# State-space mixing, masked cross-attention and feed-forward, each with layer norm

A Trainium2 kernel in raw Bass, and a series of changes to it. Each change is traced through the code, then its result is given.

The kernel takes 4096 tokens as 32 tiles of 128, two tiles to a group, and each engine runs its own queue over `SLOTS`, with the stages of a tile spread over neighbouring slots. PE writes its products into PSUM banks that `Banks.take` hands out in rotation, after a wait for the release by the bank's previous holder; `y` has a bank of its own in `banks_y`. For each half h = 2 * n + u of a tile, ACT writes the decay factors into `E`, Pool masks them, DVE multiplies them by the products of `gmat`, and PE reads the result in `y`. SBUF buffers such as `xT`, `Xt` and `E` are rings indexed modulo their slot count. Counting semaphores order all of this, and `Waits` emits a wait only when its count is above zero and above every count of that semaphore already awaited on that engine.

## The inputs

The reference program's inputs, by name, type and shape:

~~~text
x: float32 [4, 1024, 256]
ctx_1024: float32 [4, 77, 256]
mask_BxS2_bk0: bool [4, 77]
L0_attn_W_logA: float32 [16, 1, 16]
L0_attn_b_logA: float32 [16, 1]
L0_attn_W_XBC: float32 [16, 144, 16]
L0_attn_b_XBC: float32 [16, 144]
L0_attn_W_gate: float32 [16, 16, 16]
L0_attn_b_gate: float32 [16, 16]
L0_attn_W_out: float32 [256, 256]
L0_attn_b_out: float32 [256]
L0_xattn_q_w: float32 [256, 256]
L0_xattn_q_b: float32 [256]
L0_xattn_kv_w: float32 [256, 512]
L0_xattn_kv_b: float32 [512]
L0_xattn_proj_w: float32 [256, 256]
L0_xattn_proj_b: float32 [256]
L0_ffn_W1: float32 [256, 1024]
L0_ffn_b1: float32 [1024]
L0_ffn_W2: float32 [1024, 256]
L0_ffn_b2: float32 [256]
~~~

## The kernel

This version passes the check below. Parts that the changes do not touch are left out, as marked.

~~~python
from contextlib import ExitStack
import numpy as np
import concourse.bass as bass
from concourse import mybir
F = mybir.dt.float32
R = mybir.dt.float32r
U8 = mybir.dt.uint8
ALU = mybir.AluOpType
ACT = mybir.ActivationFunctionType
AX = mybir.AxisListType.X
B, T, D, H, CH, NS, S = 4, 1024, 256, 16, 16, 64, 77
NT = B * T // 128
GT = 2
NG = NT // GT
TPB = T // 128
WT = 162
NEG = -1.0e30
EPS = 1e-5
SCALE = 0.25
HS = H * S
NBLK = 10
GW = 128 * GT
DMA = 16
KD = 10
SLOTS = range(-2, NT + 7)
def blk_rows(m):
    return min(128, HS - 128 * m)
# ... lines 28 to 35 left out
PV = list(pv_blocks())
def v_blocks():
    for j, (p, m, _, _) in enumerate(PV):
        for h in (2 * p, 2 * p + 1):
            r0, r1 = max(S * h, 128 * m), min(S * h + S, 128 * m + blk_rows(m))
            if r0 < r1:
                yield j, m, h, r0, r1
V_STACKS = len(list(v_blocks()))
def is_tile(n):
    return 0 <= n < NT
def is_group(g):
    return 0 <= g < NG
def first(n):
    return n % TPB == 0
def final(n):
    return n % TPB == TPB - 1
def not_first(n):
    return n - n // TPB if n >= 0 else 0
def not_final(n):
    return n + 1 - (n + 1) // TPB if n >= 0 else 0
def cols(n):
    return slice(128 * (n % GT), 128 * (n % GT) + 128)
def halves(ap):
    return ap.rearrange("p (a b) -> p a b", a=2)
class Waits:
    def __init__(self, eng):
        self.eng, self.passed = eng, {}
    def wait_ge(self, sem, val):
        if val > self.passed.get(sem.name, 0):
            self.passed[sem.name] = val
            self.eng.wait_ge(sem, val)
class Banks:
    def __init__(self, banks):
        self.banks, self.n, self.over = banks, 0, [None] * len(banks)
    def take(self, pe, sem, val):
        k = self.n % len(self.banks)
        self.n += 1
        if self.over[k]:
            pe.wait_ge(*self.over[k])
        self.over[k] = (sem, val)
        return self.banks[k]
def build(nc, a, out):
    ctx = ExitStack()
    with ctx:
        def sb(name, shape, dt=F):
            return ctx.enter_context(nc.sbuf_tensor(name, shape, dt))
        def sem(name):
            return ctx.enter_context(nc.semaphore("s_" + name))
        psum = [ctx.enter_context(nc.psum_tensor(f"bank{i}", [128, 512], F)) for i in range(8)]
        banks, banks_y = Banks(psum[0:7]), Banks(psum[7:8])
        wtok = sb("wtok", [128, 2, WT])
        wbc = sb("wbc", [128, 2, 2, 128])
        bbc = sb("bbc", [128, 2, 8])
        tokb = sb("tokb", [128, 2 * WT], R)
        onesr = sb("onesr", [128, 128], R)
        negb = sb("negb", [128, 1])
        negl = sb("negl", [128, 1])
        wg = sb("wg", [128, 2, 128])
        gbc = sb("gbc", [128, 2])
        ident = sb("ident", [128, 128])
        tri = sb("tri", [128, 128])
        ind = sb("ind", [128, 2, 128], R)
# ... lines 98 to 113 left out
        vb = sb("vb", [128, B, len(PV), 32])
        valid = sb("valid", [S, B])
        nval = sb("nval", [S, B])
        mcol = sb("mcol", [S, B], U8)
        xT = sb("xT", [128, 3, 2, GW])
        Bc = sb("Bc", [128, 2, 8, GW])
        Cc = sb("Cc", [128, 2, 8, GW])
        Bt = sb("Bt", [128, 3, 1024])
        Xt = sb("Xt", [128, 4, 8, 48])
        la = sb("la", [128, 2, 128])
        DL = sb("DL", [128, 2, 128], R)
        RB = sb("RB", [128, 2, 512], R)
        E = sb("E", [128, 3, 2, 4, 128])
        ec = sb("ec", [128, 2, 256])
        Xd = sb("Xd", [128, 2, 256])
        St = sb("St", [128, 2, 2, 4, 32])
        ST = sb("ST", [128, 2, 128])
        yT = sb("yT", [128, 2, 256])
        xr = sb("xr", [128, 2, 256])
        x1 = sb("x1", [128, 4, 256])
        tT = sb("tT", [128, 2, 256])
        qT = sb("qT", [128, 2, 2, 128])
        P = sb("P", [128, 2, HS])
        PT = sb("PT", [128, NBLK, 128])
        oT = sb("oT", [128, 2, 256])
        x2 = sb("x2", [128, 5, 256])
        uh = sb("uh", [128, 2, GW], R)
        ul = sb("ul", [128, 2, GW], R)
        hT = sb("hT", [128, 8, GW])
        res = sb("res", [128, 2, 256])
        mx = sb("mx", [128, 2, 16])
# ... lines 145 to 155 left out
        vt = x2[0:S, :, :].rearrange("p a b -> p (a b)")[:, 0:B * 256].rearrange("p (b h c) -> p b h c", b=B, h=H)
        ld_x, ld_tok, ld_bc, ld_cst, ld_gate, ld_rb = (
            [sem(f"ld_xT{i}") for i in range(3)], sem("ld_tok"), sem("ld_bc"), sem("ld_cst"), sem("ld_gate"), sem("ld_rb"))
        ld_w, ld_w1, ld_b, ld_kv, ld_xr = sem("ld_w"), sem("ld_w1"), sem("ld_b"), sem("ld_kv"), (sem("ld_xr0"), sem("ld_xr1"))
# ... lines 160 to 189 left out
        def _(eng):
            pe = Waits(eng)
            def tok(n):
                if not is_tile(n):
                    return
                g = n // GT
                for q in range(4):
                    b_tok[n, q] = banks.take(pe, la_cp, 4 * n + q + 1)
                pe.wait_ge(ones, 1)
                pe.wait_ge(tokb_lo, 1)
                for q in range(4):
                    r = slice(32 * q, 32 * q + 2)
                    eng.matmul(b_tok[n, q][:, 0:2 * WT], onesr[r, :], tokb[r, :], start=True, stop=False)
                pe.wait_ge(ld_tok, 3 * DMA)
                pe.wait_ge(ld_x[g % 3], DMA * (g // 3 + 1))
                for h in range(2):
                    for q in range(4):
                        r = slice(32 * q, 32 * q + 32)
                        i = eng.matmul(b_tok[n, q][:, WT * h:WT * h + WT], xT[r, g % 3, h, cols(n)], wtok[r, h, :],
                                       start=False, stop=h == 1)
                        if h == 1:
                            i.then_inc(tok_mm, 1)
            def bc(g, kind):
# ... lines 213 to 217 left out
                pe.wait_ge(ld_bc, 2 * DMA)
                pe.wait_ge(ld_x[g % 3], DMA * (g // 3 + 1))
                for h in range(2):
                    for q in range(4):
# ... lines 222 to 226 left out
            def gate(n):
                if not is_tile(n):
                    return
                g = n // GT
                bk = b_gate[n] = banks.take(pe, y_gate, n + 1)
                pe.wait_ge(ld_gate, 3 * DMA)
                for h in range(2):
                    i = eng.matmul(bk[:, 128 * h:128 * h + 128], wg[:, h, :], xT[:, g % 3, h, cols(n)],
                                   start=True, stop=True)
                i.then_inc(gate_mm, 1)
            def cum(n):
                if not is_tile(n):
                    return
                bk = b_cum[n] = banks.take(pe, cum_lo, n + 1)
                pe.wait_ge(ld_cst, 3 * DMA)
                pe.wait_ge(la_cp, 4 * n + 4)
                eng.matmul(bk[:, 0:128], la[:, n % 2, :], tri[:, :], start=True, stop=True).then_inc(cum_mm, 1)
            def ecum(n):
                if not is_tile(n) or first(n):
# ... lines 246 to 249 left out
                for h in range(2):
                    i = eng.matmul(bk[:, 128 * h:128 * h + 128], ind[:, h, :], DL[:, n % 2, :], start=True, stop=True)
                i.then_inc(ec_mm, 1)
            def diff(n, u):
                if not is_tile(n):
                    return
                for r in range(2):
                    b_diff[n, u, r] = banks.take(pe, decay_exp, 4 * n + 2 * u + r + 1)
                pe.wait_ge(cum_lo, n + 1)
                pe.wait_ge(cum_rows[n % 2], 4 * DMA * (n // 2 + 1))
                for r in range(2):
                    k = slice(32 * (2 * u + r), 32 * (2 * u + r) + KD)
                    eng.matmul(b_diff[n, u, r][:, :], DL[k, n % 2, :], RB[k, n % 2, :],
                               start=True, stop=True).then_inc(diff_mm, 1)
            def gmat(n, u):
                if not is_tile(n):
                    return
                g = n // GT
                for r in range(2):
                    b_g[n, u, r] = banks.take(pe, ag, 4 * n + 2 * u + r + 1)
                pe.wait_ge(bc_silu, 16 * (g + 1))
                for q in range(4):
                    for r in range(2):
                        k = slice(64 * r, 64 * r + 64)
                        i = eng.matmul(b_g[n, u, r][:, 128 * q:128 * q + 128], Bc[k, g % 2, 2 * q + u, cols(n)],
                                       Cc[k, g % 2, 2 * q + u, cols(n)], start=True, stop=True)
                        if q == 3:
                            i.then_inc(g_mm, 1)
            def y(n, u):
                if not is_tile(n):
                    return
                if u == 0:
                    b_y[n] = banks_y.take(pe, y_sum, n + 1)
                    pe.wait_ge(tok_silu, 4 * n + 4)
                for r in range(2):
                    pe.wait_ge(ag, 4 * n + 2 * u + r + 1)
                    for q in range(4):
                        i = eng.matmul(b_y[n][32 * q:32 * q + 32, 128 * u:128 * u + 128],
                                       Xt[:, n % 4, 2 * q + u, 16 * r:16 * r + 32], E[:, (2 * n + u) % 3, r, q, :],
                                       start=u == 0 and r == 0, stop=r == 1, skip_group_check=True)
                i.then_inc(y_mm, 1)
            def inter(n):
                if not is_tile(n) or first(n):
                    return
                g = n // GT
                bk = b_inter[n] = banks.take(pe, y_dec, not_first(n))
                pe.wait_ge(bc_silu, 16 * (g + 1))
                pe.wait_ge(state_T, 2 * not_final(n - 1))
                for h in range(2):
                    for q in range(4):
                        i = eng.matmul(bk[32 * q:32 * q + 32, 128 * h:128 * h + 128], St[:, (n - 1) % 2, h, q, :],
                                       Cc[:, g % 2, 2 * q + h, cols(n)], start=True, stop=True, skip_group_check=True)
                i.then_inc(inter_mm, 1)
            def state_in(n):
                if not is_tile(n) or final(n):
                    return
                bk = b_state[n] = banks.take(pe, state, not_final(n))
                pe.wait_ge(tokb_silu, 4 * n + 4)
                pe.wait_ge(xd, 2 * not_final(n))
                for h in range(2):
                    for q in range(4):
                        p = 2 * q + h
                        i = eng.matmul(bk[32 * q:32 * q + 32, 128 * h:128 * h + 128], Xd[:, n % 2, 32 * p:32 * p + 32],
                                       Bt[:, n % 3, 128 * p:128 * p + 128], start=True, stop=True, skip_group_check=True)
                i.then_inc(state_mm, 1)
            def state_turn(n):
                if not is_tile(n) or final(n):
                    return
                bk = b_sT[n] = banks.take(pe, state_T, 2 * not_final(n))
                pe.wait_ge(state, not_final(n))
                for h in range(2):
                    i = eng.transpose(bk[:, 128 * h:128 * h + 128], ST[:, h, :], ident[:, :])
                i.then_inc(sT_mm, 1)
# ... lines 323 to 332 left out
            def x1_turn(n):
                if not is_tile(n):
                    return
                bk = b_x1T[n] = banks.take(pe, x1T, n + 1)
                pe.wait_ge(ln_out[0], n + 1)
                for k in range(2):
                    i = eng.transpose(bk[:, 128 * k:128 * k + 128], x1[:, n % 4, 128 * k:128 * k + 128], ident[:, :])
                i.then_inc(x1T_pe, 1)
# ... lines 341 to 350 left out
            def score(n):
                if not is_tile(n):
                    return
                for q in range(4):
                    b_s[n, q] = banks.take(pe, s_sub, 4 * n + q + 1)
                pe.wait_ge(mask_row, B)
                for q in range(4):
                    eng.matmul(b_s[n, q][:, 0:4 * S], onesr[32 * q:32 * q + 1, :], mr[32 * q:32 * q + 1, n // TPB, :],
                               start=True, stop=False)
                pe.wait_ge(k_diag, 4)
                pe.wait_ge(q_T, 2 * n + 2)
                for h in range(2):
                    for q in range(4):
                        r = slice(32 * q, 32 * q + 32)
                        i = eng.matmul(b_s[n, q][:, 2 * S * h:2 * S * h + 2 * S], qT[r, n % 2, h, :],
                                       kbd[r, n // TPB, h, :, :].rearrange("p r s -> p (r s)"), start=False, stop=h == 1)
                        if h == 1:
                            i.then_inc(s_mm, 1)
# ... lines 369 to 380 left out
            def pv(n):
                if not is_tile(n):
                    return
                bk = b_pv[n] = banks.take(pe, o_T, n + 1)
                pe.wait_ge(v_stack, V_STACKS * DMA)
                pe.wait_ge(pT_act, 2 * n + 2)
                pe.wait_ge(pT_dve, n + 1)
                for j, (p, m, begin, end) in enumerate(PV):
                    w, q, h = blk_rows(m), p // 2, p % 2
                    i = eng.matmul(bk[32 * q:32 * q + 32, 128 * h:128 * h + 128], vb[0:w, n // TPB, j, :], PT[0:w, m, :],
                                   start=begin and h == 0, stop=end, skip_group_check=True)
                i.then_inc(pv_mm, 1)
# ... lines 393 to 419 left out
            def ffn2(n):
                if not is_tile(n):
                    return
                bk = b_ffn2[n] = banks.take(pe, ln_add[2], n + 1)
                for m in range(8):
                    pe.wait_ge(relu, 8 * (n // GT) + m + 1)
                    i = eng.matmul(bk[:, 0:256], hT[:, m, cols(n)], w2[:, m, :], start=m == 0, stop=m == 7)
                i.then_inc(ffn2_mm, 1)
            def keys_values():
                bk = b_kv["n"] = banks.take(pe, v_norm, 2)
                pe.wait_ge(kv_one, 1)
                pe.wait_ge(kv_valid, 1)
                eng.matmul(bk[0:S, 0:B], one_s, valid[:, :], start=True, stop=True).then_inc(n_valid, 1)
                pe.wait_ge(ld_kv, 7 * DMA)
                for m in range(2):
                    bk = b_kv["k", m] = banks.take(pe, k_diag, 2 * m + 2)
                    for k in range(2):
                        i = eng.matmul(bk[:, 0:B * S], kvw[:, k, 128 * m:128 * m + 128], ctxT[:, k, :],
                                       start=k == 0, stop=k == 1)
                    i.then_inc(k_mm, 1)
                for b in range(B):
                    bk = b_kv["v", b] = banks.take(pe, v_bias, b + 1)
                    for k in range(2):
                        i = eng.matmul(bk[0:S, 0:256], ctxT[:, k, b * S:(b + 1) * S], kvw[:, k, 256:512],
                                       start=k == 0, stop=k == 1)
                    i.then_inc(v_mm, 1)
            for t in SLOTS:
                odd = t % 2
                diff(t, 1)
                tok(t + 2)
                gmat(t, 0)
                y(t - 1, 1)
                inter(t)
                gate(t - 1)
                x1_turn(t - 2)
                if odd:
                    x2_turn(t - 5)
                    x2_turn(t - 4)
                    ffn2(t - 7)
                else:
                    ffn1((t - 6) // 2, range(0, 3))
                bc((t + 2) // 2, odd)
                query(t - 2)
                cum(t + 2)
                out_proj(t - 1)
                p_turn(t - 3)
                if not odd:
                    ffn1((t - 6) // 2, range(3, 6))
                if t == 0:
                    keys_values()
                diff(t + 1, 0)
                score(t - 2)
                gmat(t, 1)
                y(t, 0)
                state_in(t)
                pv(t - 3)
                state_turn(t)
                ecum(t + 1)
                if odd:
                    ffn2(t - 6)
                else:
                    ffn1((t - 6) // 2, range(6, 8))
                attn_proj(t - 3)
        @block.scalar
        def _(eng):
            act = Waits(eng)
            def tok(n):
                if not is_tile(n):
                    return
                act.wait_ge(x_zero, 1)
                act.wait_ge(state_mm, not_final(n - 3))
                act.wait_ge(y_mm, 2 * (n - 3))
                act.wait_ge(xd, 2 * not_final(n - 4))
                for q in range(4):
                    v = b_tok[n, q][:, 0:2 * WT].rearrange("p (a c) -> p a c", c=WT)
                    act.wait_ge(tok_mm, 4 * n + q + 1)
                    eng.activation(Bt[:, n % 3, 256 * q:256 * q + 256].rearrange("p (a c) -> p a c", c=128),
                                   v[:, :, 0:128], ACT.Silu).then_inc(tokb_silu, 1)
                    eng.activation(Xt[:, n % 4, 2 * q:2 * q + 2, :].rearrange("p a (k c) -> p a k c", c=16)[:, :, 0:3:2, :],
                                   v[:, :, 128:160].rearrange("p a (r c) -> p a r c", c=16),
                                   ACT.Silu).then_inc(tok_silu, 1)
            def bc(g, kind):
                if not is_group(g):
                    return
                k, dst = 2 * g + kind, (Cc if kind else Bc)
                act.wait_ge(ld_bc, 2 * DMA)
                act.wait_ge(g_mm, 4 * GT * (g - 1))
                act.wait_ge(inter_mm, not_first(GT * (g - 1) - 1))
                for q in range(4):
                    act.wait_ge(bc_mm, 4 * k + q + 1)
                    for h in range(2):
                        p = 2 * q + h
                        eng.activation(dst[:, g % 2, p, :], b_bc[k, q][:, GW * h:GW * h + GW], ACT.Silu,
                                       bias=bbc[:, kind, p:p + 1]).then_inc(bc_silu, 1)
            def cum_top(n):
                if not is_tile(n):
                    return
                act.wait_ge(diff_mm, 4 * (n - 1))
                act.wait_ge(ec_mm, not_first(n - 2))
                act.wait_ge(cum_mm, n + 1)
                eng.copy(DL[:, n % 2, :], b_cum[n][:, 0:128]).then_inc(cum_hi, 1)
            def ecum(n):
                if not is_tile(n) or first(n):
                    return
                act.wait_ge(y_dec, not_first(n - 2))
                act.wait_ge(state, not_final(n - 2))
                act.wait_ge(ec_mm, not_first(n))
                eng.activation(ec[:, n % 2, :], b_ec[n][:, 0:256], ACT.Exp).then_inc(ec_exp, 1)
            def exp_diff(n, u):
                if not is_tile(n):
                    return
                h = 2 * n + u
                act.wait_ge(rb_init, 2)
                act.wait_ge(ind_r, 1)
                act.wait_ge(y_mm, h - 2)
                for r in range(2):
                    act.wait_ge(diff_mm, 2 * h + r + 1)
                    eng.activation(E[:, h % 3, r, :, :], b_diff[n, u, r][:, :].rearrange("p (h t) -> p h t", h=4),
                                   ACT.Exp).then_inc(decay_exp, 1)
            def state_turn(n):
                if not is_tile(n) or final(n):
                    return
                act.wait_ge(s_zero, 1)
                act.wait_ge(inter_mm, not_first(n - 1))
                act.wait_ge(sT_mm, not_final(n))
                for r in range(2):
                    k, c = slice(64 * r, 64 * r + 64), slice(16 * r, 16 * r + 16)
                    eng.copy(St[k, n % 2, :, :, c],
                             b_sT[n][k, 0:256].rearrange("p (a q c) -> p a q c", a=2, c=32)[:, :, :, c]).then_inc(state_T, 1)
            def x1_turn(n):
                if not is_tile(n):
                    return
                act.wait_ge(q_mm, n - 1)
                act.wait_ge(x1T_pe, n + 1)
                eng.copy(tT[:, n % 2, :], b_x1T[n][:, 0:256]).then_inc(x1T, 1)
# ... lines 555 to 563 left out
            def p_soft(n):
                if not is_tile(n):
                    return
                act.wait_ge(s_sub, 4 * n + 4)
                eng.activation(P[:, n % 2, :], P[:, n % 2, :], ACT.Exp, scale=SCALE).then_inc(p_exp, 1)
# ... lines 569 to 579 left out
            def o_turn(n):
                if not is_tile(n):
                    return
                act.wait_ge(proj_mm, n - 1)
                act.wait_ge(pv_mm, n + 1)
                eng.copy(oT[:, n % 2, :], b_pv[n][:, 0:256]).then_inc(o_T, 1)
            def u_top(n):
                if not is_tile(n):
                    return
                act.wait_ge(ffn1_mm, 8 * (n // GT))
                act.wait_ge(x2T_pe, n + 1)
                eng.copy(uh[:, :, cols(n)], halves(b_x2T[n][:, 0:256])).then_inc(u_hi, 1)
            def hidden(g, ms):
# ... lines 593 to 596 left out
                for m in ms:
                    act.wait_ge(ffn1_mm, 8 * g + m + 1)
                    eng.activation(hT[:, m, :], b_ffn1[g, m][:, 0:GW], ACT.Relu, bias=b1c[:, m:m + 1]).then_inc(relu, 1)
            for t in SLOTS:
                odd = t % 2
# ... lines 602 to 623 left out
        def _(eng):
            dve = Waits(eng)
            def start():
                eng.memset(onesr[:, :].bitcast(F), 1.0).then_inc(ones, 1)
                dve.wait_ge(ld_tok, 3 * DMA)
                eng.tensor_copy(tokb[:, :], tokraw).then_inc(tokb_hi, 1)
                dve.wait_ge(tokb_hi, 1)
                eng.scalar_tensor_tensor(out=tokb[:, :], in0=tokb[:, :].bitcast(F), scalar=negb[:, 0:1], in1=tokraw,
                                         op0=ALU.mult, op1=ALU.add).then_inc(tokb_lo, 1)
                eng.memset(Xt[:, :, :, :], 0.0).then_inc(x_zero, 1)
            def start_rows():
                dve.wait_ge(ld_rb, 2 * DMA)
                for i in range(2):
                    eng.tensor_copy(RB[:, i, :], rbraw).then_inc(rb_init, 1)
                eng.tensor_copy(ind[:, :, :], indraw).then_inc(ind_r, 1)
            def start_w1():
                dve.wait_ge(ld_w1, DMA)
                for k in range(2):
                    eng.tensor_copy(w1h[:, k, :], w1raw[:, k, :]).then_inc(w1_hi, 1)
                    dve.wait_ge(w1_hi, k + 1)
                    eng.tensor_tensor(w1l[:, k, :], w1raw[:, k, :], w1h[:, k, :].bitcast(F),
                                      ALU.subtract).then_inc(w1_lo, 1)
            def start_mask():
                eng.memset(one_s, 1.0).then_inc(kv_one, 1)
                dve.wait_ge(ld_kv, 7 * DMA)
                eng.tensor_scalar(valid[:, :], mcol[:, :], -1.0, 1.0, ALU.mult, ALU.add).then_inc(kv_valid, 1)
                for b in range(B):
                    eng.tensor_scalar(mr[:, b, :].rearrange("p (h s) -> p h s", s=S),
                                      mrow[:, b * S:(b + 1) * S].unsqueeze(1).to_broadcast([128, 4, S]), NEG, None,
                                      ALU.mult).then_inc(mask_row, 1)
            def keys_values():
                bk = b_kv["n"]
                dve.wait_ge(n_valid, 1)
                eng.reciprocal(nval[:, :], bk[0:S, 0:B]).then_inc(v_norm, 1)
                dve.wait_ge(v_norm, 1)
                eng.tensor_tensor(nval[:, :], bk[0:S, 0:B], nval[:, :], ALU.mult).then_inc(v_norm, 1)
                dve.wait_ge(v_norm, 2)
                eng.tensor_tensor(valid[:, :], valid[:, :], nval[:, :], ALU.mult).then_inc(v_norm, 1)
                for m in range(2):
                    dve.wait_ge(k_mm, m + 1)
                    for r in range(2):
                        eng.tensor_scalar(kbd[:, :, m, r, :], b_kv["k", m][:, 0:B * S].rearrange("p (b s) -> p b s", s=S),
                                          kbc[:, m:m + 1], par[:, r:r + 1], ALU.add, ALU.mult).then_inc(k_diag, 1)
                for b in range(B):
                    dve.wait_ge(v_mm, b + 1)
# ... lines 669 to 671 left out
                for b in range(B):
                    dve.wait_ge(v_bias, b + 1)
                    eng.tensor_scalar(vt[:, b, :, :], vt[:, b, :, :], valid[:, b:b + 1], None,
                                      ALU.mult).then_inc(v_ready, 1)
            def log_a(n):
                if not is_tile(n):
# ... lines 678 to 680 left out
                for q in range(4):
                    v = b_tok[n, q][:, 0:2 * WT].rearrange("p (a c) -> p a c", c=WT)
                    to = la[:, n % 2, :].rearrange("p (a r k) -> p a r k", a=2, r=2)[:, :, :, q:q + 5:4]
                    dve.wait_ge(tok_silu, 4 * n + q + 1)
                    eng.tensor_copy(to, v[:, :, 160:162].unsqueeze(3).to_broadcast([128, 2, 2, 2])).then_inc(la_cp, 1)
            def cum_rest(n):
                if not is_tile(n):
                    return
                dve.wait_ge(ld_gate, 3 * DMA)
                dve.wait_ge(cum_hi, n + 1)
                eng.scalar_tensor_tensor(out=DL[:, n % 2, :], in0=DL[:, n % 2, :].bitcast(F), scalar=negl[:, 0:1],
                                         in1=b_cum[n][:, 0:128], op0=ALU.mult, op1=ALU.add).then_inc(cum_lo, 1)
            def a_times_g(n, u):
                if not is_tile(n):
                    return
                h = 2 * n + u
                for r in range(2):
                    dve.wait_ge(g_mm, 2 * h + r + 1)
                    dve.wait_ge(causal, 2 * h + r + 1)
                    eng.tensor_tensor(E[:, h % 3, r, :, :], b_g[n, u, r][:, :].rearrange("p (h t) -> p h t", h=4),
                                      E[:, h % 3, r, :, :], ALU.mult).then_inc(ag, 1)
            def y_decay(n):
                if not is_tile(n) or first(n):
                    return
                dve.wait_ge(wout_mm, n - 1)
                dve.wait_ge(ec_exp, not_first(n))
                dve.wait_ge(inter_mm, not_first(n))
                eng.tensor_tensor(yT[:, n % 2, :], b_inter[n][:, 0:256], ec[:, n % 2, :], ALU.mult).then_inc(y_dec, 1)
            def y_out(n):
                if not is_tile(n):
                    return
                yt = yT[:, n % 2, :]
                dve.wait_ge(y_mm, 2 * n + 2)
                if first(n):
                    dve.wait_ge(wout_mm, n - 1)
                    eng.tensor_copy(yt, b_y[n][:, 0:256]).then_inc(y_sum, 1)
                else:
                    dve.wait_ge(y_dec, not_first(n))
                    eng.tensor_tensor(yt, b_y[n][:, 0:256], yt, ALU.add).then_inc(y_sum, 1)
                dve.wait_ge(ld_gate, 3 * DMA)
                dve.wait_ge(gate_mm, n + 1)
                dve.wait_ge(y_sum, n + 1)
                for h in range(2):
                    c = slice(128 * h, 128 * h + 128)
                    i = eng.scalar_tensor_tensor(out=yT[:, n % 2, c], in0=b_gate[n][:, c], scalar=gbc[:, h:h + 1],
                                                 in1=yT[:, n % 2, c], op0=ALU.add, op1=ALU.mult)
                i.then_inc(y_gate, 1)
            def state_add(n):
                if not is_tile(n) or final(n):
                    return
                bk = b_state[n]
                dve.wait_ge(sT_mm, not_final(n - 1))
                dve.wait_ge(state_mm, not_final(n))
                if first(n):
                    eng.tensor_copy(ST[:, :, :], halves(bk[:, 0:256])).then_inc(state, 1)
                else:
                    dve.wait_ge(ec_exp, not_first(n))
                    for m in range(2):
                        i = eng.scalar_tensor_tensor(
                            out=ST[:, m, :], in0=ST[:, m, :], scalar=ec[:, n % 2, 128 * m + 127:128 * m + 128],
                            in1=bk[:, 128 * m:128 * m + 128], op0=ALU.mult, op1=ALU.add)
                    i.then_inc(state, 1)
            def norm_stats(k, n, bk, resid, r):
# ... lines 744 to 750 left out
            def norm_out(k, n, r):
                s_ = st[:, k, n % 2, :]
                dve.wait_ge(ln_rstd[k], n + 1)
                eng.tensor_scalar(r, r, s_[:, 6:7], s_[:, 9:10], ALU.subtract, ALU.mult).then_inc(ln_out[k], 1)
            def ln1_stats(n):
                if not is_tile(n):
                    return
                dve.wait_ge(ln_add[1], n - 3)
                dve.wait_ge(x_bias, n + 1)
                dve.wait_ge(wout_mm, n + 1)
                norm_stats(0, n, b_wout[n], xr[:, n % 2, :], x1[:, n % 4, :])
            def ln1_out(n):
                if is_tile(n):
                    norm_out(0, n, x1[:, n % 4, :])
# ... lines 765 to 771 left out
            def ln2_out(n):
                if is_tile(n):
                    norm_out(1, n, x2[:, n % 5, :])
# ... lines 775 to 781 left out
            def ln3_out(n):
                if is_tile(n):
                    norm_out(2, n, res[:, n % 2, :])
            def soft_sub(n, qs):
# ... lines 786 to 788 left out
                for q in qs:
# ... lines 790 to 794 left out
                    eng.tensor_tensor(P[:, n % 2, 4 * S * q:4 * S * q + 4 * S].rearrange("p (h s) -> p h s", s=S), v,
                                      m_.unsqueeze(2).to_broadcast([128, 4, S]), ALU.subtract).then_inc(s_sub, 1)
            def soft_sum(n):
                if not is_tile(n):
# ... lines 799 to 820 left out
            for t in SLOTS:
# ... lines 822 to 845 left out
                soft_sum(t - 2)
                if odd:
                    ln3_stats(t - 6)
                ln2_stats(t - 3)
                if odd:
                    ln3_out(t - 6)
                ln2_out(t - 3)
# ... lines 853 to 855 left out
        def _(eng):
            pool = Waits(eng)
            def x_resid(n):
                if not is_tile(n):
                    return
                pool.wait_ge(ld_b, 5 * DMA)
                pool.wait_ge(ld_xr[n % 2], DMA * (n // 2 + 1))
                eng.tensor_tensor(xr[:, n % 2, :], xr[:, n % 2, :], bo[:, :], ALU.add).then_inc(x_bias, 1)
            def decay(n, u):
                if not is_tile(n):
                    return
                h = 2 * n + u
                pool.wait_ge(decay_exp, 2 * h + 2)
                if not final(n):
                    pool.wait_ge(tok_silu, 4 * n + 4)
                    pool.wait_ge(state_mm, not_final(n - 2))
                    eng.tensor_tensor(
                        Xd[:, n % 2, :].rearrange("p (q a r c) -> p q a r c", q=4, a=2, r=2)[:, :, u, :, :],
                        Xt[:, n % 4, :, :].rearrange("p (q a) (k c) -> p q a k c", a=2, c=16)[:, :, u, 0:3:2, :],
                        E[:, h % 3, :, :, 127].rearrange("p r q -> p q r").unsqueeze(3).to_broadcast([128, 4, 2, 16]),
                        ALU.mult).then_inc(xd, 1)
                for r in range(2):
                    eng.affine_select(out=E[:, h % 3, r, :, 0:127], in_=E[:, h % 3, r, :, 0:127], compare_op=ALU.is_ge,
                                      fill=0.0, base=0, pattern=[[0, 4], [1, 127]], channel_multiplier=-1).then_inc(causal, 1)
            def rstd(k, n):
                if not is_tile(n):
                    return
                s_ = st[:, k, n % 2, :]
                pool.wait_ge(ld_cst, 3 * DMA)
                pool.wait_ge(ln_aggr[k], n + 1)
                eng.tensor_scalar(s_[:, 8:9], s_[:, 7:8], EPS, None, ALU.add).then_inc(ln_eps[k], 1)
                pool.wait_ge(ln_eps[k], n + 1)
                eng.tensor_tensor(s_[:, 9:10], s_[:, 8:9], mhalf[:, 0:1], ALU.pow).then_inc(ln_rstd[k], 1)
            def ln1_rstd(n):
                rstd(0, n)
            def ln2_rstd(n):
                rstd(1, n)
            def ln3_rstd(n):
                rstd(2, n)
            def x1_bias(n):
                if not is_tile(n):
                    return
                pool.wait_ge(x1T_pe, n + 1)
                eng.tensor_tensor(x1[:, n % 4, :], x1[:, n % 4, :], bp[:, :], ALU.add).then_inc(x1b, 1)
            def x2_bias(n):
                if not is_tile(n):
                    return
                pool.wait_ge(x2T_pe, n + 1)
                eng.tensor_tensor(x2[:, n % 5, :], x2[:, n % 5, :], b2[:, :], ALU.add).then_inc(x2b, 1)
            def soft_norm(n, js):
# ... lines 906 to 908 left out
                for j in js:
                    v = P[:, n % 2, 4 * S * j:4 * S * j + 4 * S].rearrange("p (h s) -> p h s", s=S)
                    eng.tensor_tensor(v, v, rc[:, n % 2, 4 * j:4 * j + 4].unsqueeze(2).to_broadcast([128, 4, S]),
                                      ALU.mult).then_inc(p_norm, 1)
            eng.memset(St[:, :, :, :, :], 0.0).then_inc(s_zero, 1)
            eng.memset(vb[:, :, :, :], 0.0).then_inc(v_zero, 1)
            for t in SLOTS:
                odd = t % 2
                decay(t, 1)
                soft_norm(t - 3, range(0, 4))
                x1_bias(t - 2)
                if odd:
                    x2_bias(t - 5)
                    x2_bias(t - 4)
                    ln3_rstd(t - 7)
                ln1_rstd(t - 1)
                x_resid(t)
                decay(t + 1, 0)
                if odd:
                    ln3_rstd(t - 6)
                ln2_rstd(t - 3)
        @block.sync
        def _(eng):
            sp = Waits(eng)
            def load_x(g):
                if not is_group(g) or g < 2:
                    return
                sp.wait_ge(tok_mm, 4 * GT * (g - 2))
                sp.wait_ge(gate_mm, GT * (g - 2))
                sp.wait_ge(bc_mm, 8 * (g - 2))
                eng.dma_start(xT[:, g % 3, :, :], a["xT"][:, :, GW * g:GW * g + GW]).then_inc(ld_x[g % 3], DMA)
            def start():
                eng.dma_start(wtok[:, :, :], a["wtok"]).then_inc(ld_tok, DMA)
                eng.dma_start(tokraw, a["tokb"]).then_inc(ld_tok, DMA)
                eng.dma_start(negb[:, :], a["negb"]).then_inc(ld_tok, DMA)
                eng.dma_start(xT[:, 0, :, :], a["xT"][:, :, 0:GW]).then_inc(ld_x[0], DMA)
                eng.dma_start(la[:, :, :], a["la"]).then_inc(ld_la, DMA)
                eng.dma_start(wbc[:, :, :, :], a["wbc"]).then_inc(ld_bc, DMA)
                eng.dma_start(bbc[:, :, :], a["bbc"]).then_inc(ld_bc, DMA)
                eng.dma_start(tri[:, :], a["tri"]).then_inc(ld_cst, DMA)
                eng.dma_start(ident[:, :], a["ident"]).then_inc(ld_cst, DMA)
                eng.dma_start(mhalf[:, :], a["mhalf"]).then_inc(ld_cst, DMA)
                eng.dma_start(wg[:, :, :], a["wg"]).then_inc(ld_gate, DMA)
                eng.dma_start(gbc[:, :], a["gb"]).then_inc(ld_gate, DMA)
                eng.dma_start(negl[:, :], a["negl"]).then_inc(ld_gate, DMA)
                eng.dma_start(rbraw, a["rb"]).then_inc(ld_rb, DMA)
                eng.dma_start(indraw, a["ind"]).then_inc(ld_rb, DMA)
                eng.dma_start(xT[:, 1, :, :], a["xT"][:, :, GW:2 * GW]).then_inc(ld_x[1], DMA)
            def start_weights():
                for dst, name in ((bo, "bo"), (bp, "bp"), (b2, "b2"), (qbc, "qb"), (b1c, "b1")):
                    eng.dma_start(dst[:, :], a[name]).then_inc(ld_b, DMA)
                for dst, name in ((wout, "wout"), (qw, "qw"), (pw, "pw"), (w2, "w2")):
                    eng.dma_start(dst[:, :, :], a[name]).then_inc(ld_w, DMA)
                eng.dma_start(w1raw, a["w1"]).then_inc(ld_w1, DMA)
            def start_kv():
                sp.wait_ge(tokb_lo, 1)
                for dst, name in ((kvw, "kvw"), (ctxT, "ctxT"), (kbc[:, :], "kb"), (par[:, :], "par"), (bv, "bv"),
                                  (mcol[:, :], "mcol"), (mrow[:, :], "mrow")):
                    eng.dma_start(dst, a[name]).then_inc(ld_kv, DMA)
            def stack_v():
                sp.wait_ge(v_zero, 1)
                sp.wait_ge(v_ready, B)
                for j, m, h, r0, r1 in v_blocks():
                    eng.dma_start(vb[r0 - 128 * m:r1 - 128 * m, :, j, 16 * (h % 2):16 * (h % 2) + 16],
                                  vt[r0 - S * h:r1 - S * h, :, h, :]).then_inc(v_stack, DMA)
            def load_resid(n):
                if not is_tile(n):
                    return
                sp.wait_ge(ln_add[0], n - 1)
                eng.dma_start(xr[:, n % 2, :], a["x"][128 * n:128 * n + 128, :]).then_inc(ld_xr[n % 2], DMA)
            def rows(n):
                if not is_tile(n):
                    return
                sp.wait_ge(rb_init, 2)
                sp.wait_ge(diff_mm, 4 * (n - 1))
                sp.wait_ge(cum_lo, n + 1)
                for k in range(4):
                    eng.dma_start(RB[32 * k + 8:32 * k + 10, n % 2, :].rearrange("p (h t) -> p h t", h=4).bitcast(F),
                                  DL[32 * k:32 * k + 8, n % 2, :].bitcast(F)).then_inc(cum_rows[n % 2], DMA)
            def store_out(n):
                if not is_tile(n):
                    return
                sp.wait_ge(ln_out[2], n + 1)
                eng.dma_start(out[128 * n:128 * n + 128, :], res[:, n % 2, :]).then_inc(store[n % 2], DMA)
            start()
            for t in SLOTS:
                odd = t % 2
                if t == -1:
                    start_kv()
                    start_weights()
                store_out(t - 7)
                rows(t + 2)
                load_resid(t + 1)
                if not odd:
                    load_x(t // 2 + 2)
                if t == 0:
                    stack_v()
            for i in range(2):
                sp.wait_ge(store[i], DMA * NT // 2)
def kernel(x, ctx_1024, mask_BxS2_bk0, L0_attn_W_logA, L0_attn_b_logA, L0_attn_W_XBC, L0_attn_b_XBC,
           L0_attn_W_gate, L0_attn_b_gate, L0_attn_W_out, L0_attn_b_out, L0_xattn_q_w, L0_xattn_q_b,
           L0_xattn_kv_w, L0_xattn_kv_b, L0_xattn_proj_w, L0_xattn_proj_b, L0_ffn_W1, L0_ffn_b1,
           L0_ffn_W2, L0_ffn_b2):
    import concourse.bacc as _bacc
    from concourse.bass_utils import run_bass_kernel_spmd as _run
    f = np.float32
    A = np.asarray
    def kmajor(w):
        return w.reshape(-1, 128, w.shape[1]).transpose(1, 0, 2)
    def col(v):
        return v.reshape(-1, 128).T
    def rows(v, n):
        return np.broadcast_to(A(v), (n, A(v).shape[0]))
# ... lines 1022 to 1083 left out
    for name, v in arrays.items():
        v = np.ascontiguousarray(v)
        maps[f"in_{name}"] = v
        aps[name] = nc.dram_tensor(f"in_{name}", v.shape, mybir.dt.from_np(v.dtype), kind="ExternalInput").ap()
    out = nc.dram_tensor("out_0", (B * T, D), F, kind="ExternalOutput").ap()
# ... lines 1089 to 1092 left out
~~~

## The check

Each version is built for the chip and then run in the instruction-level simulator with its race detector on. The run must end, and the outputs must be finite and agree with the reference within bounds. A version can fail by a data race (a PSUM bank conflict among them), a semaphore race, a deadlock, NaN or inf, wrong values, a read of memory that it has not written, or a refusal by the build. The simulator fills memory that was never written with NaN and refuses most reads of bytes that still belong to an earlier tile.

## Change 1, to the kernel above

~~~diff
--- before.py
+++ after.py
@@ -875,8 +875,8 @@
                         E[:, h % 3, :, :, 127].rearrange("p r q -> p q r").unsqueeze(3).to_broadcast([128, 4, 2, 16]),
                         ALU.mult).then_inc(xd, 1)
                 for r in range(2):
-                    eng.affine_select(out=E[:, h % 3, r, :, 0:127], in_=E[:, h % 3, r, :, 0:127], compare_op=ALU.is_ge,
-                                      fill=0.0, base=0, pattern=[[0, 4], [1, 127]], channel_multiplier=-1).then_inc(causal, 1)
+                    eng.affine_select(out=E[:, h % 3, r, :, :], in_=E[:, h % 3, r, :, :], compare_op=ALU.is_ge, fill=0.0,
+                                      base=0, pattern=[[0, 4], [1, 128]], channel_multiplier=-1).then_inc(causal, 1)
             def rstd(k, n):
                 if not is_tile(n):
                     return
@@ -931,7 +931,7 @@
         def _(eng):
             sp = Waits(eng)
             def load_x(g):
-                if not is_group(g) or g < 2:
+                if not is_group(g):
                     return
                 sp.wait_ge(tok_mm, 4 * GT * (g - 2))
                 sp.wait_ge(gate_mm, GT * (g - 2))
@@ -941,7 +941,7 @@
                 eng.dma_start(wtok[:, :, :], a["wtok"]).then_inc(ld_tok, DMA)
                 eng.dma_start(tokraw, a["tokb"]).then_inc(ld_tok, DMA)
                 eng.dma_start(negb[:, :], a["negb"]).then_inc(ld_tok, DMA)
-                eng.dma_start(xT[:, 0, :, :], a["xT"][:, :, 0:GW]).then_inc(ld_x[0], DMA)
+                load_x(0)
                 eng.dma_start(la[:, :, :], a["la"]).then_inc(ld_la, DMA)
                 eng.dma_start(wbc[:, :, :, :], a["wbc"]).then_inc(ld_bc, DMA)
                 eng.dma_start(bbc[:, :, :], a["bbc"]).then_inc(ld_bc, DMA)
@@ -953,7 +953,6 @@
                 eng.dma_start(negl[:, :], a["negl"]).then_inc(ld_gate, DMA)
                 eng.dma_start(rbraw, a["rb"]).then_inc(ld_rb, DMA)
                 eng.dma_start(indraw, a["ind"]).then_inc(ld_rb, DMA)
-                eng.dma_start(xT[:, 1, :, :], a["xT"][:, :, GW:2 * GW]).then_inc(ld_x[1], DMA)
             def start_weights():
                 for dst, name in ((bo, "bo"), (bp, "bp"), (b2, "b2"), (qbc, "qb"), (b1c, "b1")):
                     eng.dma_start(dst[:, :], a[name]).then_inc(ld_b, DMA)
@@ -991,12 +990,16 @@
                 sp.wait_ge(ln_out[2], n + 1)
                 eng.dma_start(out[128 * n:128 * n + 128, :], res[:, n % 2, :]).then_inc(store[n % 2], DMA)
             start()
+            load_x(1)
             for t in SLOTS:
                 odd = t % 2
                 if t == -1:
                     start_kv()
                     start_weights()
-                store_out(t - 7)
+                if odd:
+                    store_out(t - 7)
+                else:
+                    store_out(t - 7)
                 rows(t + 2)
                 load_resid(t + 1)
                 if not odd:
~~~

The change masks all 128 columns of `E` in `decay`, issues the loads of groups 0 and 1 through `load_x` without its `g < 2` guard, and splits `store_out(t - 7)` into two identical branches. Two things are to be checked: whether column 127 of `E` keeps the values that `Xd` and `a_times_g` need, and whether each group is loaded into `xT` exactly once, so that `ld_x` counts match their waits.

`decay` reads `E[:, h % 3, :, :, 127]` for `Xd`, and the `affine_select` calls behind it now write that column too. They keep an element where column minus partition is at least 0, and 127 - p is never negative, so the values stay. No wait stands between this Pool read and the Pool rewrite, though, which leaves that pair unordered.

With the guard gone, `load_x(1)` runs after `start()`. The loop begins at t = -2, which is even, so `load_x(t // 2 + 2)` is `load_x(1)` again. Its counts are -8, -2 and -8, and `Waits` emits nothing. SP never awaits `ld_x[1]`, and issue order on one queue does not order the writes, so two DMAs write `xT[:, 1, :, :]` unordered. `ld_x[1]` also reaches 32, the count that group 4 should supply.

The `xT` pair is met first. SP issues the second load right behind the copies of `rows(0)`, while the first `decay` needs `diff(0, 0)`, which awaits the completion of those copies.

Verdict: it fails with a data race.

Result: the version failed with a data race.

~~~text
RaceCondition: Single-core race (core 0)
WRITE(xT) without proper synchronization with prior op WRITE(xT) that updates s_ld_xT1 to 16, but this WRITE only waited on s_ld_xT1 >= 0. Both are SDMA packets (numbered per (queue, engine) ring, over the whole run, in the order their producers registered them): prior is packets on HWDGE queue of SP (qSPDynamicHW) engines 0,1,2,3,4,5,6,7,8,9,10,11,12,13,14,15 (#15 on engine 0); current is packets on HWDGE queue of SP (qSPDynamicHW) engines 0,1,2,3,4,5,6,7,8,9,10,11,12,13,14,15 (#20 on engine 0): same ring (engine 0), but no packet from #15 up to (not including) #20 carries DMB or WB, and a bi [cut]
[cut]
~~~

## Change 2, to the kernel above

~~~diff
--- before.py
+++ after.py
@@ -488,7 +488,7 @@
                     return
                 act.wait_ge(x_zero, 1)
                 act.wait_ge(state_mm, not_final(n - 3))
-                act.wait_ge(y_mm, 2 * (n - 3))
+                act.wait_ge(y_mm, n - 3)
                 act.wait_ge(xd, 2 * not_final(n - 4))
                 for q in range(4):
                     v = b_tok[n, q][:, 0:2 * WT].rearrange("p (a c) -> p a c", c=WT)
~~~

The change lowers the `y_mm` count that the Activation engine's `tok` awaits before writing `Xt` from `2 * (n - 3)` to `n - 3`. Two things are to be checked: whether both halves of `y(n - 4)` have finished reading slot `n % 4` of `Xt` before `tok(n)` overwrites it, and whether `exp_diff` still awaits enough of `y_mm` before it rewrites a slot of `E`.

`y(n, u)` raises `y_mm` once per half, so both halves of `y(n - 4)` are done at `2 * (n - 3)`, and `n - 3` alone does not say so. `tok(n)` also awaits `tok_mm` at `4 * n + q + 1` before it writes. PE calls `tok(t + 2)` and `y(t - 1, 1)` in slot t, which puts `y(n - 4, 1)` in slot n - 3 and `tok(n)` in slot n - 2. By the Trainium skill's TensorE page, matmuls complete in program order. The first `tok_mm` of tile n therefore means that both halves have read slot `n % 4`. Pool's reads of the slot stay covered by the `xd` wait.

`exp_diff` still asks for `h - 2`. `E` has three slots, so half h rewrites the slot of half h - 3, and halves 0 to h - 3 give exactly h - 2 increments. `Waits` skips a positive count only where one at least as high was already awaited, so a smaller count in `tok` leaves `exp_diff` to emit its own. No wait has grown, so nothing new can block.

Verdict: it passes the check.

Result: the version passed the check.

## Change 3, to the kernel above

~~~diff
--- before.py
+++ after.py
@@ -875,8 +875,8 @@
                         E[:, h % 3, :, :, 127].rearrange("p r q -> p q r").unsqueeze(3).to_broadcast([128, 4, 2, 16]),
                         ALU.mult).then_inc(xd, 1)
                 for r in range(2):
-                    eng.affine_select(out=E[:, h % 3, r, :, 0:127], in_=E[:, h % 3, r, :, 0:127], compare_op=ALU.is_ge,
-                                      fill=0.0, base=0, pattern=[[0, 4], [1, 127]], channel_multiplier=-1).then_inc(causal, 1)
+                    eng.affine_select(out=E[:, h % 3, r, :, :], in_=E[:, h % 3, r, :, :], compare_op=ALU.is_ge, fill=0.0,
+                                      base=0, pattern=[[0, 4], [1, 128]], channel_multiplier=-1).then_inc(causal, 1)
             def rstd(k, n):
                 if not is_tile(n):
                     return
@@ -931,7 +931,7 @@
         def _(eng):
             sp = Waits(eng)
             def load_x(g):
-                if not is_group(g) or g < 2:
+                if not is_group(g):
                     return
                 sp.wait_ge(tok_mm, 4 * GT * (g - 2))
                 sp.wait_ge(gate_mm, GT * (g - 2))
@@ -941,7 +941,7 @@
                 eng.dma_start(wtok[:, :, :], a["wtok"]).then_inc(ld_tok, DMA)
                 eng.dma_start(tokraw, a["tokb"]).then_inc(ld_tok, DMA)
                 eng.dma_start(negb[:, :], a["negb"]).then_inc(ld_tok, DMA)
-                eng.dma_start(xT[:, 0, :, :], a["xT"][:, :, 0:GW]).then_inc(ld_x[0], DMA)
+                load_x(0)
                 eng.dma_start(la[:, :, :], a["la"]).then_inc(ld_la, DMA)
                 eng.dma_start(wbc[:, :, :, :], a["wbc"]).then_inc(ld_bc, DMA)
                 eng.dma_start(bbc[:, :, :], a["bbc"]).then_inc(ld_bc, DMA)
@@ -953,7 +953,6 @@
                 eng.dma_start(negl[:, :], a["negl"]).then_inc(ld_gate, DMA)
                 eng.dma_start(rbraw, a["rb"]).then_inc(ld_rb, DMA)
                 eng.dma_start(indraw, a["ind"]).then_inc(ld_rb, DMA)
-                eng.dma_start(xT[:, 1, :, :], a["xT"][:, :, GW:2 * GW]).then_inc(ld_x[1], DMA)
             def start_weights():
                 for dst, name in ((bo, "bo"), (bp, "bp"), (b2, "b2"), (qbc, "qb"), (b1c, "b1")):
                     eng.dma_start(dst[:, :], a[name]).then_inc(ld_b, DMA)
@@ -991,6 +990,7 @@
                 sp.wait_ge(ln_out[2], n + 1)
                 eng.dma_start(out[128 * n:128 * n + 128, :], res[:, n % 2, :]).then_inc(store[n % 2], DMA)
             start()
+            load_x(1)
             for t in SLOTS:
                 odd = t % 2
                 if t == -1:
@@ -999,7 +999,7 @@
                 store_out(t - 7)
                 rows(t + 2)
                 load_resid(t + 1)
-                if not odd:
+                if not odd and t >= 0:
                     load_x(t // 2 + 2)
                 if t == 0:
                     stack_v()
~~~

The change masks all 128 columns of `E` in `decay`, and issues every `xT` load through `load_x`, with groups 0 and 1 before the loop and the loop's calls limited to `t >= 0`. Two things are to be checked: whether each group is loaded exactly once with `ld_x` counts matching their waits, and whether column 127 of `E` is read for `Xd` before, and left unchanged by, `affine_select`.

`load_x(0)` in `start()` issues the same DMA as the line it replaces, and `load_x(1)` follows `start()`. The loop calls `load_x(t // 2 + 2)` for even t from 0, which gives groups 2 to 15 before `is_group` stops it. For groups 0 and 1 the counts are negative, and `Waits` emits nothing. Each group adds 16 to `ld_x[g % 3]` once, as `DMA * (g // 3 + 1)` expects.

In `decay`, the `tensor_tensor` for `Xd` reads `E[:, h % 3, :, :, 127]`. The next Pool instruction, `affine_select`, now writes `E[:, h % 3, r, :, :]`, column 127 included, where `0:127` did not overlap. Every wait stands before the read, and none on `xd` stands between the two, whereas `rstd` awaits `ln_eps[k]` between its dependent Pool instructions. The rewrite is unordered with the read, a data race from h = 0 on.

Only the detector's rule is broken. By the Trainium skill's GPSIMD page each core finishes its own 16 partitions before the next instruction, and 127 - p >= 0 rewrites equal values.

Verdict: it fails with a data race.

Result: the version failed with a data race.

~~~text
RaceCondition: Single-core race (core 0)
WRITE(E) without proper synchronization with prior op READ(E) which is Pool instruction #8, but this WRITE is only synchronized with Pool instructions through #4.
Prior Instruction I-12027 :  PL TensorTensor wait:S[s_tok_silu]>=4 out=[dt.float32@Xd_set:[[512, 128], [64, 4], [1, 32]]] in=[dt.float32@Xt_set:[[1536, 128], [96, 4], [32, 2], [1, 16]], dt.float32@E_set+127:[[3072, 128], [128, 4], [512, 2], [0, 16]]] op=AluOpType.mult  update:S[s_xd]++1
Current Instruction I-12028 :  PL TensorScalarAffineSelect out=[dt.float32@E_set:[[3072, 128], [1, 512]]] in=[R[Pool_zero], dt.float32@E_set:[[3072, 128], [1, 512]]] base=0 pattern=[[0, 4], [1, 128]] channel_multiplier=-1 compare_op=AluOpType.is_ge fill_value=nan  update:S[s_causal]++1
~~~

## Change 4, on top of change 2

~~~diff
--- before.py
+++ after.py
@@ -82,7 +82,7 @@
         def sem(name):
             return ctx.enter_context(nc.semaphore("s_" + name))
         psum = [ctx.enter_context(nc.psum_tensor(f"bank{i}", [128, 512], F)) for i in range(8)]
-        banks, banks_y = Banks(psum[0:7]), Banks(psum[7:8])
+        banks = Banks(psum)
         wtok = sb("wtok", [128, 2, WT])
         wbc = sb("wbc", [128, 2, 2, 128])
         bbc = sb("bbc", [128, 2, 8])
@@ -123,7 +123,7 @@
         la = sb("la", [128, 2, 128])
         DL = sb("DL", [128, 2, 128], R)
         RB = sb("RB", [128, 2, 512], R)
-        E = sb("E", [128, 3, 2, 4, 128])
+        E = sb("E", [128, 4, 2, 4, 128])
         ec = sb("ec", [128, 2, 256])
         Xd = sb("Xd", [128, 2, 256])
         St = sb("St", [128, 2, 2, 4, 32])
@@ -275,18 +275,18 @@
                                        Cc[k, g % 2, 2 * q + u, cols(n)], start=True, stop=True)
                         if q == 3:
                             i.then_inc(g_mm, 1)
-            def y(n, u):
-                if not is_tile(n):
-                    return
-                if u == 0:
-                    b_y[n] = banks_y.take(pe, y_sum, n + 1)
-                    pe.wait_ge(tok_silu, 4 * n + 4)
-                for r in range(2):
-                    pe.wait_ge(ag, 4 * n + 2 * u + r + 1)
-                    for q in range(4):
-                        i = eng.matmul(b_y[n][32 * q:32 * q + 32, 128 * u:128 * u + 128],
-                                       Xt[:, n % 4, 2 * q + u, 16 * r:16 * r + 32], E[:, (2 * n + u) % 3, r, q, :],
-                                       start=u == 0 and r == 0, stop=r == 1, skip_group_check=True)
+            def y(n):
+                if not is_tile(n):
+                    return
+                bk = b_y[n] = banks.take(pe, y_sum, n + 1)
+                pe.wait_ge(tok_silu, 4 * n + 4)
+                pe.wait_ge(ag, 4 * n + 4)
+                for u in range(2):
+                    for r in range(2):
+                        for q in range(4):
+                            i = eng.matmul(bk[32 * q:32 * q + 32, 128 * u:128 * u + 128],
+                                           Xt[:, n % 4, 2 * q + u, 16 * r:16 * r + 32], E[:, (2 * n + u) % 4, r, q, :],
+                                           start=u == 0 and r == 0, stop=r == 1, skip_group_check=True)
                 i.then_inc(y_mm, 1)
             def inter(n):
                 if not is_tile(n) or first(n):
@@ -448,7 +448,7 @@
                 diff(t, 1)
                 tok(t + 2)
                 gmat(t, 0)
-                y(t - 1, 1)
+                y(t - 1)
                 inter(t)
                 gate(t - 1)
                 x1_turn(t - 2)
@@ -470,7 +470,6 @@
                 diff(t + 1, 0)
                 score(t - 2)
                 gmat(t, 1)
-                y(t, 0)
                 state_in(t)
                 pv(t - 3)
                 state_turn(t)
@@ -531,10 +530,10 @@
                 h = 2 * n + u
                 act.wait_ge(rb_init, 2)
                 act.wait_ge(ind_r, 1)
-                act.wait_ge(y_mm, h - 2)
+                act.wait_ge(y_mm, n - 1)
                 for r in range(2):
                     act.wait_ge(diff_mm, 2 * h + r + 1)
-                    eng.activation(E[:, h % 3, r, :, :], b_diff[n, u, r][:, :].rearrange("p (h t) -> p h t", h=4),
+                    eng.activation(E[:, h % 4, r, :, :], b_diff[n, u, r][:, :].rearrange("p (h t) -> p h t", h=4),
                                    ACT.Exp).then_inc(decay_exp, 1)
             def state_turn(n):
                 if not is_tile(n) or final(n):
@@ -710,7 +709,7 @@
                 if not is_tile(n):
                     return
                 yt = yT[:, n % 2, :]
-                dve.wait_ge(y_mm, 2 * n + 2)
+                dve.wait_ge(y_mm, n + 1)
                 if first(n):
                     dve.wait_ge(wout_mm, n - 1)
                     eng.tensor_copy(yt, b_y[n][:, 0:256]).then_inc(y_sum, 1)
@@ -872,10 +871,10 @@
                     eng.tensor_tensor(
                         Xd[:, n % 2, :].rearrange("p (q a r c) -> p q a r c", q=4, a=2, r=2)[:, :, u, :, :],
                         Xt[:, n % 4, :, :].rearrange("p (q a) (k c) -> p q a k c", a=2, c=16)[:, :, u, 0:3:2, :],
-                        E[:, h % 3, :, :, 127].rearrange("p r q -> p q r").unsqueeze(3).to_broadcast([128, 4, 2, 16]),
+                        E[:, h % 4, :, :, 127].rearrange("p r q -> p q r").unsqueeze(3).to_broadcast([128, 4, 2, 16]),
                         ALU.mult).then_inc(xd, 1)
                 for r in range(2):
-                    eng.affine_select(out=E[:, h % 3, r, :, 0:127], in_=E[:, h % 3, r, :, 0:127], compare_op=ALU.is_ge,
+                    eng.affine_select(out=E[:, h % 4, r, :, 0:127], in_=E[:, h % 4, r, :, 0:127], compare_op=ALU.is_ge,
                                       fill=0.0, base=0, pattern=[[0, 4], [1, 127]], channel_multiplier=-1).then_inc(causal, 1)
             def rstd(k, n):
                 if not is_tile(n):
~~~

The change merges the two `y` calls of a tile into one with a single `y_mm` increment, pools all eight PSUM banks in `banks`, and gives `E` four slots. Two things are to be checked: whether every `banks.take` awaits a release that needs no later PE work, and whether `exp_diff`, `decay`, `a_times_g` and `y` address the same slot of `E` for each `h`.

`y(n)` is called in slot n + 1 and releases its bank on `y_sum` n + 1. `y_out(n)` raises that after `y_mm` n + 1, which `y(n)` itself supplies, and, for a tile that is not first, after `y_dec`, which needs `inter(n)` in slot n. It awaits `gate_mm` only afterwards. By its own waits the new take releases without PE work behind it.

`exp_diff`, `decay` and `y` index `E` by h % 4. `a_times_g` is not in the diff and keeps `E[:, h % 3, r, :, :]` for input and output. The two agree for h = 0, 1 and 2. At h = 3, `a_times_g(1, 1)` works on slot 0, while the decay of that half lies in slot 3.

Slot 0 is also what `exp_diff(2, 0)` writes, since 4 % 4 = 0. That activation awaits `y_mm` 1 and `diff_mm`, nothing about half 3. `a_times_g(1, 1)` awaits `g_mm` and `causal`; behind `causal` stands `decay_exp` 8, and `exp_diff(2, 0)` makes increments 9 and 10. No line orders the DVE read against that ACT write. Slot 3 also reaches `y(1)` unmultiplied.

Verdict: it fails with a data race.

Result: the version failed with a data race.

~~~text
RaceCondition: Single-core race (core 0)
READ(E) without proper synchronization with prior op WRITE(E) which is Activation instruction #80, but this READ is only synchronized with Activation instructions through #79.
Prior Instruction I-6843 : ACT Activation wait:S[s_diff_mm]>=9 out=[dt.float32@E_set:[[4096, 128], [1, 512]]] in=[dt.float32@bank0_set:[[512, 128], [1, 512]], 0, 1, 0] func=ActivationFunctionType.Exp  update:S[s_decay_exp]++1
Current Instruction I-9089 : DVE TensorTensor wait:S[s_causal]>=7 out=[dt.float32@E_set:[[4096, 128], [1, 512]]] in=[dt.float32@bank2_set:[[512, 128], [1, 512]], dt.float32@E_set:[[4096, 128], [1, 512]]] op=AluOpType.mult  update:S[s_ag]++1
~~~

## Change 5, on top of change 2

~~~diff
--- before.py
+++ after.py
@@ -82,7 +82,7 @@
         def sem(name):
             return ctx.enter_context(nc.semaphore("s_" + name))
         psum = [ctx.enter_context(nc.psum_tensor(f"bank{i}", [128, 512], F)) for i in range(8)]
-        banks, banks_y = Banks(psum[0:7]), Banks(psum[7:8])
+        banks = Banks(psum)
         wtok = sb("wtok", [128, 2, WT])
         wbc = sb("wbc", [128, 2, 2, 128])
         bbc = sb("bbc", [128, 2, 8])
@@ -123,7 +123,7 @@
         la = sb("la", [128, 2, 128])
         DL = sb("DL", [128, 2, 128], R)
         RB = sb("RB", [128, 2, 512], R)
-        E = sb("E", [128, 3, 2, 4, 128])
+        E = sb("E", [128, 4, 2, 4, 128])
         ec = sb("ec", [128, 2, 256])
         Xd = sb("Xd", [128, 2, 256])
         St = sb("St", [128, 2, 2, 4, 32])
@@ -275,18 +275,18 @@
                                        Cc[k, g % 2, 2 * q + u, cols(n)], start=True, stop=True)
                         if q == 3:
                             i.then_inc(g_mm, 1)
-            def y(n, u):
-                if not is_tile(n):
-                    return
-                if u == 0:
-                    b_y[n] = banks_y.take(pe, y_sum, n + 1)
-                    pe.wait_ge(tok_silu, 4 * n + 4)
-                for r in range(2):
-                    pe.wait_ge(ag, 4 * n + 2 * u + r + 1)
-                    for q in range(4):
-                        i = eng.matmul(b_y[n][32 * q:32 * q + 32, 128 * u:128 * u + 128],
-                                       Xt[:, n % 4, 2 * q + u, 16 * r:16 * r + 32], E[:, (2 * n + u) % 3, r, q, :],
-                                       start=u == 0 and r == 0, stop=r == 1, skip_group_check=True)
+            def y(n):
+                if not is_tile(n):
+                    return
+                bk = b_y[n] = banks.take(pe, y_sum, n + 1)
+                pe.wait_ge(tok_silu, 4 * n + 4)
+                pe.wait_ge(ag, 4 * n + 4)
+                for u in range(2):
+                    for r in range(2):
+                        for q in range(4):
+                            i = eng.matmul(bk[32 * q:32 * q + 32, 128 * u:128 * u + 128],
+                                           Xt[:, n % 4, 2 * q + u, 16 * r:16 * r + 32], E[:, (2 * n + u) % 4, r, q, :],
+                                           start=u == 0 and r == 0, stop=r == 1, skip_group_check=True)
                 i.then_inc(y_mm, 1)
             def inter(n):
                 if not is_tile(n) or first(n):
@@ -448,7 +448,7 @@
                 diff(t, 1)
                 tok(t + 2)
                 gmat(t, 0)
-                y(t - 1, 1)
+                y(t - 1)
                 inter(t)
                 gate(t - 1)
                 x1_turn(t - 2)
@@ -470,7 +470,6 @@
                 diff(t + 1, 0)
                 score(t - 2)
                 gmat(t, 1)
-                y(t, 0)
                 state_in(t)
                 pv(t - 3)
                 state_turn(t)
@@ -531,10 +530,10 @@
                 h = 2 * n + u
                 act.wait_ge(rb_init, 2)
                 act.wait_ge(ind_r, 1)
-                act.wait_ge(y_mm, h - 2)
+                act.wait_ge(y_mm, n - 1)
                 for r in range(2):
                     act.wait_ge(diff_mm, 2 * h + r + 1)
-                    eng.activation(E[:, h % 3, r, :, :], b_diff[n, u, r][:, :].rearrange("p (h t) -> p h t", h=4),
+                    eng.activation(E[:, h % 4, r, :, :], b_diff[n, u, r][:, :].rearrange("p (h t) -> p h t", h=4),
                                    ACT.Exp).then_inc(decay_exp, 1)
             def state_turn(n):
                 if not is_tile(n) or final(n):
@@ -697,8 +696,8 @@
                 for r in range(2):
                     dve.wait_ge(g_mm, 2 * h + r + 1)
                     dve.wait_ge(causal, 2 * h + r + 1)
-                    eng.tensor_tensor(E[:, h % 3, r, :, :], b_g[n, u, r][:, :].rearrange("p (h t) -> p h t", h=4),
-                                      E[:, h % 3, r, :, :], ALU.mult).then_inc(ag, 1)
+                    eng.tensor_tensor(E[:, h % 4, r, :, :], b_g[n, u, r][:, :].rearrange("p (h t) -> p h t", h=4),
+                                      E[:, h % 4, r, :, :], ALU.mult).then_inc(ag, 1)
             def y_decay(n):
                 if not is_tile(n) or first(n):
                     return
~~~

The change merges the two `y` calls of a tile into one with a single `y_mm` increment, pools all eight PSUM banks in `banks`, and gives `E` four slots. Two things are to be checked: whether every wait on `y_mm`, including that in `y_out`, asks for a count reachable at that point, and whether `exp_diff`, `decay`, `a_times_g` and `y` address the same slot of `E`.

`y(n)` raises `y_mm` once, 32 times over the run. `tok` asks for `n - 3` and `exp_diff` for `n - 1`, counts that earlier `y` calls supply. `y_out` still asks for `2 * n + 2`, which is 2 for tile 0 and 64 for tile 31. The last is never reached, so this wait is a fault that ends in deadlock.

`exp_diff`, `a_times_g` and `y` index `E` by h % 4, while `decay` keeps h % 3. At h = 3, `decay(1, 1)` therefore selects into slot 0, where half 0 lies for `y(0)`. It awaits `decay_exp` 8. Behind that, `exp_diff(1, 1)` awaits `diff_mm` 8 and `y_mm` 0, which emits nothing. PE issues `diff(1, 1)` at the head of slot 1 and `y(0)` later in that slot. Nothing holds Pool's write until PE has read slot 0.

This clash comes first. `y_out(0)` passes only after `y(1)`, whose `ag` 8 needs `causal` from `decay(1, 1)`, while `y(0)` and `decay(1, 1)` await no increment of `y_out`.

Verdict: it fails with a data race.

Result: the version failed with a data race.

~~~text
RaceCondition: Single-core race (core 0)
WRITE(E) without proper synchronization with prior op READ(E) which is PE instruction #133, but this WRITE is only synchronized with PE instructions through #112.
Prior Instruction I-244 :  PE Matmult wait:S[s_tok_silu]>=4 out=[dt.float32@bank7_set:[[512, 32], [1, 128]]] in=[dt.float32@E_set:[[4096, 128], [1, 128]], dt.float32@Xt_set:[[1536, 128], [1, 32]]] start_tensor_calc=True stop_tensor_calc=False tile_size=(128, 32) tile_position=(0, 0) 
Current Instruction I-12010 :  PL TensorScalarAffineSelect out=[dt.float32@E_set:[[4096, 128], [128, 4], [1, 127]]] in=[R[Pool_zero], dt.float32@E_set:[[4096, 128], [128, 4], [1, 127]]] base=0 pattern=[[0, 4], [1, 127]] channel_multiplier=-1 compare_op=AluOpType.is_ge fill_value=nan  update:S[s_causal]++1
~~~
